# A change to a kernel

A Trainium2 kernel in raw Bass. Each change is traced through the code before it is run; then its result is given, and at the end why.

## The inputs

From the reference program:

~~~python
kernel_name = 'mk_sandwich_d1_jaxref_r4_401f01'
_drawn_inputs = setup_inputs
def setup_inputs(seed: int=0):
    np.random.seed(seed)
    _w = jnp.asarray
    def _L0_attn_setup():
        import jax, jax.numpy as jnp
        import numpy as np
        EMBED_DIM = 256
        NUM_HEADS = 16
        HEAD_DIM = EMBED_DIM // NUM_HEADS
        BATCH = 2
        SEQ = 512
        key = jax.random.key(seed)
        ks = jax.random.split(key, 9)
        f16 = jnp.float16
        def w(k):
            return (jax.random.normal(k, (EMBED_DIM, EMBED_DIM), dtype=jnp.float32) * 0.02).astype(f16)
        def b(k):
            return (jax.random.normal(k, (EMBED_DIM,), dtype=jnp.float32) * 0.02).astype(f16)
        hidden = (jax.random.normal(ks[0], (BATCH, SEQ, EMBED_DIM), dtype=jnp.float32) * 0.5).astype(f16)
        return {'hidden_states': hidden, 'wq': w(ks[1]), 'bq': b(ks[2]), 'wk': w(ks[3]), 'bk': b(ks[4]), 'wv': w(ks[5]), 'bv': b(ks[6]), 'wo': w(ks[7]), 'bo': b(ks[8])}
    _L0_attn_in = _L0_attn_setup()
    def _L0_ffn_setup():
        import jax, jax.numpy as jnp
        import numpy as np
        D, F, E, K = (256, 688, 8, 2)
        key = jax.random.key(seed)
        k0, k1, k2, k3, k4 = jax.random.split(key, 5)
        s = 0.02
        x = jax.random.normal(k0, (2, 128, D), jnp.float32)
        Ws = jax.random.normal(k1, (D, E), jnp.float32) * s
        bs = jnp.zeros((E,), jnp.float32)
        Wg = jax.random.normal(k2, (E, D, F), jnp.float32) * s
        Wu = jax.random.normal(k3, (E, D, F), jnp.float32) * s
        Wd = jax.random.normal(k4, (E, F, D), jnp.float32) * s
        return {'x': x, 'Ws': Ws, 'bs': bs, 'Wg': Wg, 'Wu': Wu, 'Wd': Wd}
    _L0_ffn_in = _L0_ffn_setup()
    _d = {'L0_attn_hidden_states': _L0_attn_in['hidden_states'], 'L0_attn_wq': _L0_attn_in['wq'], 'L0_attn_bq': _L0_attn_in['bq'], 'L0_attn_wk': _L0_attn_in['wk'], 'L0_attn_bk': _L0_attn_in['bk'], 'L0_attn_wv': _L0_attn_in['wv'], 'L0_attn_bv': _L0_attn_in['bv'], 'L0_attn_wo': _L0_attn_in['wo'], 'L0_attn_bo': _L0_attn_in['bo'], 'L0_ffn_Ws': _L0_ffn_in['Ws'], 'L0_ffn_bs': _L0_ffn_in['bs'], 'L0_ffn_Wg': _L0_ffn_in['Wg'], 'L0_ffn_Wu': _L0_ffn_in['Wu'], 'L0_ffn_Wd': _L0_ffn_in['Wd']}
    _x0 = _d['L0_attn_hidden_states']
    _d['L0_attn_hidden_states'] = jax.random.normal(jax.random.fold_in(jax.random.key(seed), 1), (8, 512, 256), dtype=_x0.dtype)
    del _x0
    return _d
def setup_inputs(seed=0):
    import zlib
    import numpy as np
    out = dict(_drawn_inputs(seed))
    spreads = {'L0_ffn_bs': (0.0, 0.1)}
    factors = {}
    for name, (base, spread) in spreads.items():
        noise = np.random.default_rng([zlib.crc32(name.encode()), seed]).standard_normal(out[name].shape)
        drawn = base * np.exp(spread * noise) if base else spread * noise
        out[name] = jnp.asarray(drawn.astype(out[name].dtype))
    for name, factor in factors.items():
        out[name] = (out[name] * factor).astype(out[name].dtype)
    return out
~~~

## The kernel

This version passes the check below. Parts that the changes do not touch are left out, as marked.

~~~python
from contextlib import ExitStack
import concourse.bass as bass
from concourse import mybir
ALU = mybir.AluOpType
ACT = mybir.ActivationFunctionType
AX = mybir.AxisListType
F32 = mybir.dt.float32
F16 = mybir.dt.float16
BF16 = mybir.dt.bfloat16
U32 = mybir.dt.uint32
P = 128
B, T, D = 8, 512, 256
H, HD = 16, 16
KD = D // P
QT = T // P
G, J = 4, 4
NT = B * QT
E, F = 8, 688
FC = -(-F // P)
FR = F - (FC - 1) * P
TILES_OF = ((0,), (1, 3), (2,))
FILLS = [(j, tiles) for tiles in TILES_OF for j in range(J)]
S_FILLS = [((j + J // 2) % J, tiles) for tiles in ((2, 0), (1,), (3,)) for j in range(J)]
CUTS = len(TILES_OF)
NF = len(FILLS)
def width(key_tiles):
    return sum(T - P * kt for kt in key_tiles)
P_COL = {(kt, j): sum(width(tiles) for _, tiles in FILLS[:i]) + width(tiles[:m])
         for i, (j, tiles) in enumerate(FILLS) for m, kt in enumerate(tiles)}
P_COLS = sum(width(tiles) for _, tiles in FILLS)
TOP = 2
TS = 2 * P
REGION = B * T + TS
TILES = (TOP * B * T + E * (TS - 1)) // TS
SPARE_TILES = TILES - TOP * B * T // TS
ROWS = E * REGION + (SPARE_TILES + 1) * TS
RESULTS = TOP * B * T + (E + SPARE_TILES + 1) * TS
W = D + 4
GU_UP = (FC - 1) * P
GU_LAST = 2 * GU_UP
GU = GU_LAST + P // 2 + FR
PV_LAG = 7
LN_EPS = 1e-5
LN_EPS16 = 2.0 ** -24 * 168
WSCALE = 256.0
HSCALE = 64.0
MASK = -10000.0
INV_SCALE = float(HD) ** 0.5
def hold(eng, sem, value, spare):
    eng.wait_ge(sem, value)
    eng.sem_inc(spare, 1)
class Chain:
    def __init__(self, eng, sem, spare):
        self.eng, self.sem, self.spare, self.base, self.n = eng, sem, spare, 0, 0
    def link(self, ins):
        ins.then_inc(self.sem, 1)
        self.n += 1
        hold(self.eng, self.sem, self.base + self.n, self.spare)
    def mark(self, ins):
        ins.then_inc(self.sem, 1)
        self.n += 1
    def settle(self):
        hold(self.eng, self.sem, self.base + self.n, self.spare)
    def rebase(self, base):
        self.base, self.n = base, 0
def build(nc, x, wq, wk, wv, wo, bq, bk, bv, bo, ws, bs, wg, wu, wd, out):
    x1_dram = nc.dram_tensor("x1_rows", [NT * P, D], F16).ap()
    xs_dram = nc.dram_tensor("dispatch_rows", [ROWS, W // 2], F32).ap()
    ys_dram = nc.dram_tensor("expert_rows", [RESULTS, D], F32).ap()
    outer = ExitStack()
    with outer:
        def sb(stack, name, shape, dt):
            return stack.enter_context(nc.sbuf_tensor(name, shape, dt))
        def sem(name):
            return outer.enter_context(nc.semaphore(name))
        spare = sem("spare")
        bank = [outer.enter_context(nc.psum_tensor(f"bank{i}", [P, 512], F32)) for i in range(8)]
        keep = {
            "ident": sb(outer, "ident", [P, P], F16),
            "gu": [sb(outer, f"gu_part{i}", [P, E * KD * GU], F16) for i in range(2)],
            "wd": [sb(outer, f"wd_part{i}", [P, E * FC * D], F16) for i in range(2)],
# ... lines 82 to 94 left out
def scatter_rows(gp, keep, xs_dram, part, parts):
    n = TOP * QT
    for i in range(part * n // parts, (part + 1) * n // parts):
        t, r = i // TOP, i % TOP
        gp.indirect_dma_start(
            out=xs_dram[:, :], in_=keep["rows"][:, t, r, :], in_offset=None,
            out_offset=bass.IndirectOffsetOnAxis(ap=keep["slot"][:, t, r:r + 1], axis=0),
        ).then_inc(keep["scattered"], 16)
def attention(nc, sb, sem, spare, bank, keep, x, wq, wk, wv, wo, bq, bk, bv, bo, ws, bs, wg, wu, wd,
              x1_dram, xs_dram):
    x_v = x.rearrange("b (t p) d -> b p t d", p=P)
    x1_v = x1_dram.rearrange("(b t p) d -> b p t d", t=QT, p=P)
    ident = keep["ident"]
    stack = ExitStack()
    with stack:
        wq_sb = sb(stack, "wq_sb", [P, KD, G, P], F16)
        wk_sb = sb(stack, "wk_sb", [P, KD, G, P], F16)
        wv_sb = sb(stack, "wv_sb", [P, KD, D], F16)
        wo_sb = sb(stack, "wo_sb", [P, KD, D], F16)
        bq16 = sb(stack, "bq16", [P, G], F16)
        bk16 = sb(stack, "bk16", [P, G], F16)
# ... lines 116 to 124 left out
        before = sb(stack, "before", [P, P], F16)
# ... lines 126 to 156 left out
        both = sb(stack, "both", [P, QT, E], F16)
# ... lines 158 to 168 left out
        S_BANK, ST_BANK = (bank[0], bank[1]), (bank[2], bank[3])
        PV_BANK, Q_BANK, K_BANK, M_BANK = bank[4], bank[5], bank[6], bank[7]
        M16 = M_BANK[:, :].bitcast(F16)
        spares = pT[:, 0:(SPARE_TILES + 1) * (TS // P) * W].rearrange("p (e t w) -> p e t w", t=TS // P, w=W)
        OUT = PV_BANK[:, :].rearrange("p (t j c) -> p t j c", t=QT, j=J)
        LOGITS = K_BANK[:, 0:QT * E].rearrange("p (t e) -> p t e", t=QT)
        RANKS = K_BANK[:, 64:64 + QT * E].rearrange("p (t e) -> p t e", t=QT)
        TOTAL = K_BANK[:, 128:128 + E]
# ... lines 177 to 179 left out
        pool_const = sem("pool_const")
        const_ready = sem("const_ready")
        zero_ready = sem("zero_ready")
        bias_ready = sem("bias_ready")
        var_ready = sem("var_ready")
        veps_ready = sem("veps_ready")
        std_ready = sem("std_ready")
        cen_ready = sem("cen_ready")
        rstd_ready = sem("rstd_ready")
        xn_ready = sem("xn_ready")
        v_out = sem("v_out")
        q_filled, q_taken = sem("q_filled"), sem("q_taken")
        k_filled, k_taken = sem("k_filled"), sem("k_taken")
        m_filled, m_taken = sem("m_filled"), sem("m_taken")
        s_mm = sem("s_mm")
        s_max = sem("s_max")
        st_mm = sem("st_mm")
        p_ready = sem("p_ready")
        pv_mm = sem("pv_mm")
        att_out = sem("att_out")
        x1_ready = sem("x1_ready")
        xn2_ready = sem("xn2_ready")
        x1_out = sem("x1_out")
        both_ready = sem("both_ready")
        dif_ready = sem("dif_ready")
        e1_ready = sem("e1_ready")
        slot_ready = sem("slot_ready")
        cut_ready = sem("cut_ready")
        ids_ready = sem("ids_ready")
        spare_ready = sem("spare_ready")
        copy_ready = sem("copy_ready")
        zeros_out = sem("zeros_out")
        dve_chain = sem("dve_chain")
        ws_chain = sem("ws_chain")
        y16_ready = sem("y16_ready")
        piece_in = [sem(f"piece_in{j}") for j in range(2)]
        hi_ready = sem("hi_ready")
        scaled_ready = sem("scaled_ready")
        lo_ready = sem("lo_ready")
        LAST = G * B - 1
        AT_Q, AT_K, AT_V, AT_MAXIMA = (1, 2), (3, 4), 5, (6, 7)
        AT_ATT_T, AT_NEXT_T, AT_Y, AT_XN2_T = ((0, 7), (0, 8)), ((0, 10), (0, 11)), ((1, 0), (1, 2)), (2, 11)
        AT_LOGITS, AT_RANKS = (3, 1), (3, 8)
        VALUES_AT = {8: (0, 1), 9: (2, 3), 10: (4, 5), 11: (6,)}
        LATE_AT = {0: (7,), 2: (8, 9), 3: (10, 11)}
        AT_TAKE_ATT, AT_TAKE_V = 4, 7
        AT_NEXT_NORM = ((0, 0), (0, 1), (0, 1), (0, 2), (0, 3), (0, 5), (0, 6))
        AT_FINISH = ((1, 1), (1, 3), (1, 4), (1, 5), (1, 6), (1, 7), (1, 8), (1, 9),
                     (2, 0), (2, 1), (2, 2), (2, 3), (2, 4), (2, 5), (2, 6), (2, 7), (2, 8), (2, 9))
        AT_ROUTE = ((3, 2), (3, 3), (3, 3), (3, 4), (3, 5), (3, 6))
        AT_SLOTS = ((3, 9), (3, 10), (3, 11), (3, 11))
        AT_SCATTER = ((0, 1), (0, 2), (1, 0), (1, 2))
        def uses_of():
            q, k, m = [], [], [("xnT", 0)]
            for g in range(G - 1):
                q.append(("q", g))
                k.append(("k", g))
                m.append(("v", g))
            q.append(("max", 0))
            for b in range(B + 1):
                for g in range(G):
                    grp, chain = G * b + g, b > 0
                    project = grp + 3 <= LAST
                    if chain and g == 1:
                        k.append(("y0", b - 1))
                        m.append(("y1", b - 1))
                    if chain and g == 3:
                        k.append(("logits", b - 1))
                    if project:
                        q.append(("q", grp + 3))
                        k.append(("k", grp + 3))
                        m.append(("v", grp + 3))
                    if grp + 1 <= LAST:
                        q.append(("max", grp + 1))
                    if chain and g == 0:
                        m.append(("attT", b - 1))
                    if g == 0 and b < B - 1:
                        m.append(("xnT", b + 1))
                    if chain and g == 2:
                        m.append(("xn2T", b - 1))
                    if chain and g == 3:
                        k.append(("ranks", b - 1))
            return {key: n for bank_uses in (q, k, m) for n, key in enumerate(bank_uses)}
        USE = uses_of()
        PIECES = 3 * E
        EARLY = 6
        PIECES_AT = {(b, g): tuple(range(EARLY + 2 * (G * b + g), min(EARLY + 2 * (G * b + g) + 2, PIECES)))
                     for b in range(B) for g in range(G)}
        def stage_of(n):
            which = n % 3
            if which == 1:
                return stage[n % 2][:, :]
            return stage[n % 2][:, 0:KD * F]
        def landed(n):
            return sum(16 * (2 if m % 3 == 1 else 1) for m in range(n % 2, n + 1, 2))
        def places(n, part):
            e, which = n // 3, n % 3
            if which == 1:
                return ((keep["wd"][part][:, e * (FC * D):(e + 1) * (FC * D)], stage_of(n)),)
            dst = keep["gu"][part][:, e * (KD * GU):(e + 1) * (KD * GU)].rearrange("p (k c) -> p k c", k=KD)
            src = stage_of(n).rearrange("p (k f) -> p k f", k=KD)
            at, last_at = (0, GU_LAST) if which == 0 else (GU_UP, GU_LAST + P // 2)
            return ((dst[:, :, at:at + GU_UP], src[:, :, 0:GU_UP]),
                    (dst[:, :, last_at:last_at + FR], src[:, :, GU_UP:F]))
        with nc.Block() as block:
            @block.sync
            def _(sp):
                def load_x(dst, b, signal):
                    sp.dma_start(dst[:, :, :], x_v[b, :, :, :]).then_inc(signal, 16)
                def load_piece(n):
# ... lines 290 to 292 left out
                    if which == 1:
# ... lines 294 to 296 left out
                        sp.dma_start(st[0:FR, (FC - 1) * D:FC * D], wd[e, (FC - 1) * P:F, :]).then_inc(signal, 16)
                    else:
                        sp.dma_start(stage_of(n).rearrange("p (k f) -> p k f", k=KD),
                                     (wg, None, wu)[which][e, :, :].rearrange("(k p) f -> p k f", p=P)
                                     ).then_inc(signal, 16)
                def batch(b):
                    first = EARLY + 2 + 2 * G * b
                    def pieces(lo, hi):
                        for n in range(first + lo, min(first + hi, PIECES)):
                            load_piece(n)
                    pieces(0, 2)
                    if b < B - 2:
                        sp.wait_ge(xn_ready, b + 2)
                        load_x(x_sb, b + 2, x_in)
                    pieces(2, 4)
                    if b:
                        sp.wait_ge(x1_ready, b)
                        sp.dma_start(x1_v[b - 1, :, :, :], x1[:, :, :]).then_inc(x1_out, 16)
                    load_x(xr_sb, b, xr_in)
                    pieces(4, 2 * G)
                sp.sem_inc(x1_out, 16)
                load_x(x_sb, 0, x_in)
                for dst, src in ((wq_sb[:, :, :, :], wq), (wk_sb[:, :, :, :], wk), (wv_sb[:, :, :], wv),
                                 (wo_sb[:, :, :], wo), (bq16[:, :], bq), (bk16[:, :], bk),
                                 (bv_sb[:, :], bv.partition_broadcast(P)),
                                 (bo_sb[:, :], bo.partition_broadcast(P)),
# ... lines 323 to 342 left out
            def _(pool):
# ... lines 344 to 347 left out
                ch.link(gp.memset(ones[:, :], 1.0))
                any_f = dict(allow_small_or_imprecise_dtypes=True)
                ch.link(gp.iota(spare_ids[:, :, :], [[TS, SPARE_TILES + 1], [1, TS // P]],
                                base=TOP * B * T + E * TS, channel_multiplier=TS // P, **any_f))
                ch.link(gp.iota(ids[:, :, :], [[TOP * P, QT], [1, TOP]], base=0, channel_multiplier=TOP, **any_f))
                pool.sem_inc(ids_ready, 1)
                ch.link(gp.iota(iota8[:, :], [[1, E]], base=0, channel_multiplier=0,
                                allow_small_or_imprecise_dtypes=True))
                ch.link(gp.iota(keep["fill"][:, :], [[REGION, E]], base=0, channel_multiplier=0,
                                allow_small_or_imprecise_dtypes=True))
                ch.link(gp.iota(keep["first"][:, :], [[REGION, E]], base=0, channel_multiplier=0,
                                allow_small_or_imprecise_dtypes=True))
                for part in keep["gu"]:
                    ch.link(gp.memset(part[:, :].rearrange("p (r c) -> p r c", c=GU)[:, :, GU_LAST + FR:GU_LAST + P // 2],
                                      0.0))
                ch.link(gp.memset(ident[:, :], 0.0))
                ch.link(gp.affine_select(out=ident[:, :], in_=ident[:, :], compare_op=ALU.not_equal, fill=1.0,
                                         base=0, pattern=[[-1, P]], channel_multiplier=1))
                ch.link(gp.memset(before[:, :], 0.0))
# ... lines 367 to 377 left out
                def rsqrt(n):
                    pool.wait_ge(var_ready, n + 1)
                    gp.tensor_scalar(veps[:, :], mv[:, :, 1], LN_EPS16, None, ALU.add).then_inc(veps_ready, 1)
                    pool.wait_ge(veps_ready, n + 1)
                    gp.tensor_tensor(std[:, :], veps[:, :], power[:, 0, :], ALU.pow).then_inc(std_ready, 1)
                    pool.wait_ge(std_ready, n + 1)
                    gp.tensor_tensor(rstd[:, :], std[:, :], power[:, 1, :], ALU.pow).then_inc(rstd_ready, 1)
                def low_part(n):
                    pool.wait_ge(scaled_ready, n + 1)
                    for (dst, src), (high, _) in zip(places(n, 1), places(n, 0)):
                        last = gp.tensor_tensor(dst, src, high, ALU.subtract)
                    last.then_inc(lo_ready, 1)
                def cut(grp, c):
                    pool.wait_ge(p_ready, NF * grp + J * (c + 1) + 2)
                    tiles = TILES_OF[c]
                    at = P_COL[tiles[0], 0]
                    banks = pT[:, at:at + J * width(tiles)].rearrange("p (j n) -> p j n", j=J)
                    for kt in tiles:
                        at = P_COL[kt, 0] - P_COL[tiles[0], 0]
                        diagonal = banks[:, :, at:at + P]
                        last = gp.affine_select(out=diagonal, in_=diagonal, compare_op=ALU.is_ge, fill=0.0, base=0,
                                                pattern=[[0, J], [1, P]], channel_multiplier=-1)
                    last.then_inc(cut_ready, 1)
                def batch(b):
                    first, in_last, scattering = b == 0, b == B - 1, b >= 2
                    for g in range(G):
                        for c in range(CUTS):
                            at = (g, c)
                            if at == (0, 0) and not in_last:
                                rsqrt(1 if first else 3 * b - 1)
                            cut(G * b + g, c)
                            if at == (1, 1) and not first:
                                rsqrt(3 * b - (1 if in_last else 0))
                            if at == (2, 0) and not first:
                                rsqrt(3 * b + 1 - (1 if in_last else 0))
                            if c < len(PIECES_AT[b, g]):
                                low_part(PIECES_AT[b, g][c])
                            if at in AT_SCATTER and scattering:
                                if at == AT_SCATTER[0]:
                                    pool.wait_ge(slot_ready, b - 1)
                                    pool.wait_ge(copy_ready, b - 1)
                                scatter_rows(gp, keep, xs_dram, AT_SCATTER.index(at), len(AT_SCATTER))
# ... lines 420 to 430 left out
            def _(act):
# ... lines 432 to 437 left out
                def take_xnT(b):
                    act.wait_ge(m_filled, USE["xnT", b] + 1)
                    sc.activation(xnT[:, :, :], m16, ACT.Copy).then_inc(m_taken, 1)
                def take_q(grp):
                    act.wait_ge(q_filled, USE["q", grp] + 1)
                    sc.activation(qT[:, grp % G, :], Q_BANK[:, :], ACT.Identity, bias=bq_sb[:, grp % G:grp % G + 1]
                                  ).then_inc(q_taken, 1)
                def take_k(grp):
                    act.wait_ge(k_filled, USE["k", grp] + 1)
                    sc.activation(kT[:, grp % G, :], K_BANK[:, :], ACT.Identity, bias=bk_sb[:, grp % G:grp % G + 1]
                                  ).then_inc(k_taken, 1)
                def take_q_max(grp):
                    act.wait_ge(q_filled, USE["max", grp] + 1)
                    sc.activation(qT[:, grp % G, :], Q_BANK[:, :], ACT.Copy).then_inc(q_taken, 1)
                def high_part(n):
                    act.wait_ge(piece_in[n % 2], landed(n))
                    for dst, src in places(n, 0):
                        last = sc.activation(dst, src, ACT.Copy, scale=WSCALE)
                    last.then_inc(hi_ready, 1)
                def scale_stage(n):
                    act.wait_ge(hi_ready, n + 1)
                    sc.activation(stage_of(n), stage_of(n), ACT.Copy, scale=WSCALE).then_inc(scaled_ready, 1)
                def take_attT(b):
                    act.wait_ge(m_filled, USE["attT", b] + 1)
                    sc.activation(attT[:, :, :], m16, ACT.Copy).then_inc(m_taken, 1)
                def take_xn2T(b):
                    act.wait_ge(m_filled, USE["xn2T", b] + 1)
                    sc.activation(attT[:, :, :], m16, ACT.Copy).then_inc(m_taken, 1)
                def copy_rows(b):
                    act.wait_ge(xn2_ready, b + 1)
                    sc.activation(rows16[:, :, 1, 0:D], xn2, ACT.Copy).then_inc(copy_ready, 1)
                def weight(b):
                    act.wait_ge(dif_ready, b + 1)
                    sc.activation(e1[:, :], dif[:, :], ACT.Exp).then_inc(e1_ready, 1)
                def batch(b, first, in_last):
                    for g in range(G):
                        grp = G * b + g
                        for i, (j, tiles) in enumerate(FILLS):
                            lo, hi = P_COL[tiles[0], j], P_COL[tiles[0], j] + width(tiles)
                            act.wait_ge(st_mm, NF * grp + i + 1)
                            act.wait_ge(pv_mm, NF * grp + i + 1)
                            sc.activation(pT[:, lo:hi], ST_BANK[i % 2][:, 0:hi - lo], ACT.Exp,
                                          scale=1.0 / INV_SCALE).then_inc(p_ready, 1)
                            if i == AT_Q[1] + 1 and grp + 3 <= LAST:
                                take_q(grp + 3)
                            if i == AT_K[1] + 1 and grp + 3 <= LAST:
                                take_k(grp + 3)
                            if i == AT_MAXIMA[1] + 1 and grp < LAST:
                                take_q_max(grp + 1)
                            if (g, i) == (0, 9) and not first:
                                take_attT(b - 1)
                            if (g, i) == (0, 11) and not in_last:
                                take_xnT(b + 1)
                            if (g, i) == (3, 0) and not first:
                                take_xn2T(b - 1)
                            if (g, i) == (3, 2) and not first:
                                copy_rows(b - 1)
                            if (g, i) == (3, 5) and not first:
                                weight(b - 1)
                            if i in (3, 7) and i // 4 < len(PIECES_AT[b, g]):
                                high_part(PIECES_AT[b, g][i // 4])
                            if i in (4, 8) and i // 4 <= len(PIECES_AT[b, g]):
                                scale_stage(PIECES_AT[b, g][i // 4 - 1])
# ... lines 501 to 519 left out
            def _(dve):
# ... lines 521 to 531 left out
                HALVES = (range(QT // 2), range(QT // 2, QT))
                def norm_stats(src, half):
                    for t in HALVES[half]:
                        last = v.bn_stats(stats[:, t, :], src[:, t, :])
                    if half:
                        ch.mark(last)
                def norm_moments(n):
                    ch.settle()
                    for t in range(QT):
                        last = v.bn_aggr(mv[:, t, :], stats[:, t, :])
                    last.then_inc(var_ready, 1)
                def norm_centre(src, n, half):
                    if half == 0:
                        dve.wait_ge(var_ready, n + 1)
                    for t in HALVES[half]:
                        last = v.tensor_scalar(cen[:, t, :], src[:, t, :], mv[:, t, 0:1], None, ALU.subtract)
                    if half:
                        last.then_inc(cen_ready, 1)
                def norm_scale(dst, n, half):
                    if half == 0:
                        dve.wait_ge(cen_ready, n + 1)
                        dve.wait_ge(rstd_ready, n + 1)
                    for t in HALVES[half]:
                        last = v.tensor_scalar(dst[:, t, :], cen[:, t, :], rstd[:, t:t + 1], None, ALU.mult)
                    return last
                def take_v(grp):
# ... lines 558 to 560 left out
                    v.tensor_copy(v16[:, :, :], M_BANK[:, 0:QT * J * HD].rearrange("p (t c) -> p t c", t=QT)
                                  ).then_inc(m_taken, 1)
                    dve.wait_ge(m_taken, USE["v", grp] + 1)
                    g = grp % G
                    for t in range(QT):
# ... lines 566 to 569 left out
                def maxima(grp, g, i):
                    j, tiles = S_FILLS[i]
                    at = 0
                    dve.wait_ge(s_mm, NF * grp + i + 1)
                    for qt in tiles:
                        n = P * (qt + 1)
                        last = v.tensor_tensor_reduce(
                            out=unused[:, i % 2, at:at + n], in0=S_BANK[i % 2][:, at:at + n], in1=mask[:, T - n:T],
                            scale=-1.0, scalar=3.0e38, op0=ALU.add, op1=ALU.min,
                            accum_out=nmax[:, g % 2, qt, 32 * j + HD:32 * j + HD + 1])
                        at += n
                    last.then_inc(s_max, 1)
                def take_att(grp, g):
                    dve.wait_ge(pv_mm, NF * (grp + 2))
                    o = PV_BANK[:, :].rearrange("p (t j c) -> p t j c", t=QT, j=J)
                    ch.link(v.reciprocal(rden[:, :, :], o[:, :, :, HD]))
                    for t in range(QT):
                        last = v.tensor_tensor(att[:, t, 64 * g:64 * (g + 1)].rearrange("p (j d) -> p j d", j=J),
                                               o[:, t, :, 0:HD],
                                               rden[:, t, :].unsqueeze(2).broadcast_to([P, J, HD]), ALU.mult)
                    last.then_inc(att_out, 1)
                def take_y(b, half):
                    filled, taken, source = ((k_filled, k_taken, K_BANK), (m_filled, m_taken, M_BANK))[half]
                    dve.wait_ge(filled, USE[f"y{half}", b] + 1)
                    v.tensor_copy(y[:, 2 * half:2 * half + 2, :], source[:, :].rearrange("p (t d) -> p t d", t=2)
                                  ).then_inc(taken, 1)
                def bias_y(b):
                    dve.wait_ge(k_taken, USE["y0", b] + 1)
                    dve.wait_ge(m_taken, USE["y1", b] + 1)
                    for t in range(QT):
                        last = v.tensor_tensor(y[:, t, :], y[:, t, :], bo_sb[:, :], ALU.add)
                    last.then_inc(y16_ready, 1)
                def add_x(b):
                    ch.settle()
                    dve.wait_ge(xr_in, 16 * b + 16)
                    dve.wait_ge(x1_out, 16 * b + 16)
                    v.tensor_tensor(x1[:, :, :], xr_sb[:, :, :], y[:, :, :], ALU.add).then_inc(x1_ready, 1)
# ... lines 607 to 640 left out
                def route(b, at):
                    if at == 0:
                        dve.wait_ge(k_filled, USE["logits", b] + 1)
                        v.tensor_tensor(logit[:, :, :], LOGITS, bs_sb[:, :].unsqueeze(1).broadcast_to([P, QT, E]),
                                        ALU.add).then_inc(k_taken, 1)
                    elif at == 1:
                        dve.wait_ge(k_taken, USE["logits", b] + 1)
                        for t in range(QT):
                            last = v.max(top[:, t, :], logit[:, t, :])
# ... lines 650 to 669 left out
                def slots(b, at):
                    if at == 0:
                        dve.wait_ge(k_filled, USE["ranks", b] + 1)
                        ch.mark(v.tensor_tensor(row[:, :, :], RANKS,
                                                keep["fill"][:, :].unsqueeze(1).broadcast_to([P, QT, E]), ALU.add))
                        dve.wait_ge(e1_ready, b + 1)
                        ch.mark(v.tensor_scalar(den[:, :], e1[:, :], 1.0, None, ALU.add))
                    elif at == 1:
                        ch.settle()
                        v.tensor_tensor(keep["fill"][:, :], keep["fill"][:, :], TOTAL, ALU.add).then_inc(k_taken, 1)
                        v.reciprocal(wts[:, :, 0], den[:, :])
                        for r in range(TOP):
# ... lines 682 to 696 left out
                def next_norm(b, n, at, first=False):
# ... lines 698 to 705 left out
                    elif at in (5, 6):
                        if at == 5 and not first:
                            dve.wait_ge(m_filled, USE["xnT", b - 1] + 1)
                        last = norm_scale(xn, n, at - 5)
                        if at == 6:
                            last.then_inc(xn_ready, 1)
                def batch(b, first, in_last):
                    for g in range(G):
                        grp = G * b + g
                        ahead = grp + 2 <= LAST
                        if ahead:
                            dve.wait_ge(q_filled, USE["max", grp] + 1)
                        for i in range(NF):
                            if ahead:
                                maxima(grp + 2, (g + 2) % G, i)
                            if i == AT_TAKE_ATT and not (first and g == 0):
                                if g == 1 and not first:
                                    dve.wait_ge(m_filled, USE["attT", b - 1] + 1)
                                take_att(grp - 1, (g - 1) % G)
                            for n, at in enumerate(AT_NEXT_NORM):
                                if at == (g, i) and not in_last:
                                    next_norm(b + 1, 1 if first else 3 * b - 1, n)
                            for n, at in enumerate(AT_FINISH):
                                if at == (g, i) and not first:
                                    finish(b - 1, 3 * b - (1 if in_last else 0), n)
                            for n, at in enumerate(AT_ROUTE):
                                if at == (g, i) and not first:
                                    route(b - 1, n)
                            for n, at in enumerate(AT_SLOTS):
                                if at == (g, i) and not first:
                                    slots(b - 1, n)
                            if i == AT_TAKE_V and grp + 3 <= LAST:
                                take_v(grp + 3)
                for at in range(len(AT_NEXT_NORM)):
                    next_norm(0, 0, at, first=True)
                dve.wait_ge(bias_ready, 2)
                dve.wait_ge(w_in, 16 * 10)
# ... lines 743 to 750 left out
                for n in range(3):
                    src = ws_f if n == 0 else ws_r
                    wch.link(v.tensor_copy(ws_part[:, :, n, :], src[:, :, :]))
                    if n < 2:
# ... lines 755 to 765 left out
            def _(pe):
                mm = nc.tensor.matmul
                def transpose4(key, src, halves):
                    if 0 in halves:
                        pe.wait_ge(m_taken, USE[key])
                    for k in halves:
                        for t in range(QT):
                            last = nc.tensor.transpose(M16[:, T * k + P * t:T * k + P * (t + 1)],
                                                       src[:, t, P * k:P * (k + 1)], ident[:, :])
                    if KD - 1 in halves:
                        last.then_inc(m_filled, 1)
                def project_q(grp, k):
                    if k == 0:
                        pe.wait_ge(q_taken, USE["q", grp])
                    last = mm(Q_BANK[:, :], wq_sb[:, k, grp % G, :], xnT[:, k, :], start=(k == 0), stop=(k == KD - 1))
                    if k == KD - 1:
                        last.then_inc(q_filled, 1)
                def project_k(grp, k):
                    if k == 0:
                        pe.wait_ge(k_taken, USE["k", grp])
                    last = mm(K_BANK[:, :], wk_sb[:, k, grp % G, :], xnT[:, k, :], start=(k == 0), stop=(k == KD - 1))
                    if k == KD - 1:
                        last.then_inc(k_filled, 1)
                def project_v(grp):
                    g = grp % G
                    pe.wait_ge(m_taken, USE["v", grp])
                    for t in range(QT):
                        for k in range(KD):
                            last = mm(M_BANK[:, 64 * t:64 * (t + 1)], xnT[:, k, P * t:P * (t + 1)],
                                      wv_sb[:, k, 64 * g:64 * (g + 1)], start=(k == 0), stop=(k == KD - 1))
                    last.then_inc(m_filled, 1)
                def scores_qk(g, i):
                    (j, tiles), at = S_FILLS[i], 0
                    for qt in tiles:
                        n = P * (qt + 1)
                        last = mm(S_BANK[i % 2][:, at:at + n], qT[32 * j:32 * j + 32, g, P * qt:P * (qt + 1)],
                                  kT[32 * j:32 * j + 32, g, 0:n], start=True, stop=True)
                        at += n
                    last.then_inc(s_mm, 1)
                def scores_kq(g, i):
                    (j, tiles), at = FILLS[i], 0
                    for kt in tiles:
                        n = T - P * kt
                        last = mm(ST_BANK[i % 2][:, at:at + n], kT[32 * j:32 * j + 32, g, P * kt:P * (kt + 1)],
                                  qT[32 * j:32 * j + 32, g, P * kt:T], start=True, stop=True)
                        at += n
                    last.then_inc(st_mm, 1)
                def add_maxima(grp, half):
                    g = grp % G
                    if half == 0:
                        pe.wait_ge(s_max, NF * (grp + 1))
                        pe.wait_ge(q_taken, USE["max", grp])
                        mm(Q_BANK[:, :], ident[:, :], qT[:, g, :], start=True, stop=False)
                    else:
                        for t in range(QT):
                            last = mm(Q_BANK[:, P * t:P * (t + 1)], nmax[:, g % 2, t, :], ident[:, :],
                                      start=False, stop=(t == QT - 1))
                        last.then_inc(q_filled, 1)
                def values(grp, i):
                    g = grp % G
                    j, tiles = FILLS[i]
                    if i == 0 and grp:
                        pe.wait_ge(att_out, grp)
                    if i == 0:
                        pe.wait_ge(v_out, grp + 1)
                    if j == 0:
                        pe.wait_ge(cut_ready, CUTS * grp + i // J + 1)
                    for kt in tiles:
                        for qt in range(kt, QT):
                            at = P_COL[kt, j] + P * (qt - kt)
                            last = mm(OUT[:, qt, j, 0:HD + 1], pT[:, at:at + P], va[:, g, kt, j, :],
                                      start=(i == 0 and qt == 0), stop=(i == NF - 1 and qt == QT - 1))
                    last.then_inc(pv_mm, 1)
                def project_out(b, half):
                    filled, taken, target = ((k_filled, k_taken, K_BANK), (m_filled, m_taken, M_BANK))[half]
                    pe.wait_ge(m_taken, USE["attT", b] + 1)
                    pe.wait_ge(taken, USE[f"y{half}", b])
                    for t in (2 * half, 2 * half + 1):
                        for k in range(KD):
                            last = mm(target[:, D * (t % 2):D * (t % 2 + 1)], attT[:, k, P * t:P * (t + 1)],
                                      wo_sb[:, k, :], start=(k == 0), stop=(k == KD - 1))
                    last.then_inc(filled, 1)
                def logits(b):
                    pe.wait_ge(m_taken, USE["xn2T", b] + 1)
                    pe.wait_ge(k_taken, USE["logits", b])
                    for t in range(QT):
                        for s in range(3 * KD):
                            last = mm(LOGITS[:, t, :], attT[:, s // 3, P * t:P * (t + 1)], ws_part[:, s // 3, s % 3, :],
                                      start=(s == 0), stop=(s == 3 * KD - 1))
                    last.then_inc(k_filled, 1)
                def ranks(b):
                    pe.wait_ge(both_ready, b + 1)
                    pe.wait_ge(k_taken, USE["ranks", b])
                    for t in range(QT):
                        for s in range(t + 1):
                            mm(RANKS[:, t, :], (before if s == t else ones)[:, :], both[:, s, :],
                               start=(s == 0), stop=(s == t))
                    for s in range(QT):
                        last = mm(TOTAL, ones[:, :], both[:, s, :], start=(s == 0), stop=(s == QT - 1))
                    last.then_inc(k_filled, 1)
                def batch(b, first, in_last):
                    for g in range(G):
                        grp = G * b + g
                        ahead, project, chain = grp + 2 <= LAST, grp + 3 <= LAST, not first
                        pe.wait_ge(q_taken, USE["max", grp] + 1)
                        if ahead:
                            pe.wait_ge(q_taken, USE["q", grp + 2] + 1)
                            pe.wait_ge(k_taken, USE["k", grp + 2] + 1)
                        for i in range(NF):
                            pe.wait_ge(p_ready, NF * grp + i + 1)
                            scores_kq(g, i)
                            if ahead:
                                pe.wait_ge(s_max, NF * (grp + 2) + i - 1)
                                scores_qk((g + 2) % G, i)
                            if grp:
                                for n in LATE_AT.get(i, ()):
                                    values(grp - 1, n)
                            for n in VALUES_AT.get(i, ()):
                                values(grp, n)
                            if project:
                                if i == AT_Q[0] and g == 1:
                                    pe.wait_ge(m_taken, USE["xnT", b + 1] + 1)
                                if i in AT_Q:
                                    project_q(grp + 3, AT_Q.index(i))
                                if i in AT_K:
                                    project_k(grp + 3, AT_K.index(i))
                                if i == AT_V:
                                    project_v(grp + 3)
                            if i in AT_MAXIMA and grp < LAST:
                                add_maxima(grp + 1, AT_MAXIMA.index(i))
                            if chain:
                                if (g, i) == AT_ATT_T[0]:
                                    pe.wait_ge(att_out, grp)
                                if (g, i) in AT_ATT_T:
                                    transpose4(("attT", b - 1), att, (AT_ATT_T.index((g, i)),))
                                if (g, i) in AT_Y:
                                    project_out(b - 1, AT_Y.index((g, i)))
                                if (g, i) == AT_XN2_T:
                                    pe.wait_ge(xn2_ready, b)
                                    transpose4(("xn2T", b - 1), xn2, range(KD))
                                if (g, i) == AT_LOGITS:
                                    logits(b - 1)
                                if (g, i) == AT_RANKS:
                                    ranks(b - 1)
                            if not in_last:
                                if (g, i) == AT_NEXT_T[0]:
                                    pe.wait_ge(xn_ready, b + 2)
                                if (g, i) in AT_NEXT_T:
                                    transpose4(("xnT", b + 1), xn, (AT_NEXT_T.index((g, i)),))
                pe.wait_ge(const_ready, 1)
                pe.wait_ge(xn_ready, 1)
                transpose4(("xnT", 0), xn, range(KD))
                pe.wait_ge(w_in, 16 * 10)
                pe.wait_ge(m_taken, USE["xnT", 0] + 1)
                def first_scores(grp):
                    pe.wait_ge(k_taken, USE["k", grp] + 1)
                    for i in range(NF):
                        n = NF * grp + i
                        if n >= 2:
                            pe.wait_ge(s_max, n - 1)
                        scores_qk(grp, i)
                for g in range(G - 1):
                    for k in range(KD):
                        project_q(g, k)
                    for k in range(KD):
                        project_k(g, k)
                    project_v(g)
                pe.wait_ge(q_taken, USE["q", G - 2] + 1)
                first_scores(0)
                for half in range(2):
                    add_maxima(0, half)
                first_scores(1)
                for b in range(B):
                    batch(b, b == 0, b == B - 1)
                for at in sorted(LATE_AT):
                    for n in LATE_AT[at]:
# ... lines 942 to 946 left out
                pe.wait_ge(xn2_ready, B)
                transpose4(("xn2T", B - 1), xn2, range(KD))
                logits(B - 1)
                ranks(B - 1)
def experts(nc, sb, sem, spare, bank, keep, x1_all, x1_in, x1_dram, xs_dram, ys_dram):
    NTILE = TILES
    PAIRS = (NTILE - 1) // 2
    UNROLL = 4
    TAIL = [(i // 2, i % 2) for i in range(2 * PAIRS, NTILE)]
    TT = TS // P
    CP = FC // 2
    M_MAX = B * T // TS
    ident, gu_part, wd_part = keep["ident"], keep["gu"], keep["wd"]
    stack = ExitStack()
    with stack:
# ... lines 962 to 988 left out
        G_BANK, U_BANK, Y_BANK = bank[0:3], bank[3:6], bank[6:8]
# ... lines 990 to 1007 left out
        def block_of(n):
            if n < CP - 1:
                return slice(0, P), n, slice(0, 2 * TS), G_BANK[n][:, :], U_BANK[n][:, :]
            c = CP - 1
            if n == c:
                return slice(0, P), c, slice(0, TS), G_BANK[c][:, 0:TS], G_BANK[c][:, TS:2 * TS]
            both = U_BANK[c][:, 0:TS]
            return slice(0, FR), c, slice(TS, 2 * TS), both[0:FR, :], both[P // 2:P // 2 + FR, :]
        NB = CP + 1
        def rows_of(dram, row):
            return dram[bass.ds(row, TS), :].rearrange("(t p) d -> p t d", p=P)
        with nc.Block() as block:
            @block.sync
            def _(sp):
                def load(h, j):
                    row = sp.value_load(table[0:1, 0, bass.ds(2 * h + j, 1)], min_val=0, max_val=ROWS - TS)
                    sp.dma_start(xin[j][:, :, :], rows_of(xs_dram, row)).then_inc(xin_in[j], 16)
# ... lines 1025 to 1035 left out
                def reload(h, j):
                    hold(sp, xT_mm, 2 * h + j + 1, spare)
                    hold(sp, taken, 2 * h + j + 1, spare)
                    load(h + 1, j)
# ... lines 1040 to 1045 left out
            def _(pool):
                gp = nc.gpsimd
                any_f = dict(allow_small_or_imprecise_dtypes=True)
                gp.iota(iota_m[:, :], [[TS, M_MAX]], base=0, channel_multiplier=0, **any_f).then_inc(consts, 1)
                gp.iota(iota_i[:, :], [[1, NTILE]], base=0, channel_multiplier=0, **any_f).then_inc(consts, 1)
# ... lines 1051 to 1054 left out
                def store(h, j):
                    hold(pool, y_ready, 2 * h + j + 2, spare)
                    for t in range(TT):
                        gp.indirect_dma_start(
                            out=ys_dram[:, :], in_=y_sb[j][:, t, :], in_offset=None,
                            out_offset=bass.IndirectOffsetOnAxis(ap=dest[j][:, t:t + 1], axis=0),
                        ).then_inc(ys_out[j], 16)
# ... lines 1062 to 1071 left out
                def take_xT(i, j):
                    act.wait_ge(xT_mm, i + 1)
                    sc.activation(xT[j][:, :, :], XT16.rearrange("p (k t) -> p k t", k=KD), ACT.Copy
                                  ).then_inc(xT_ready, 1)
                def tile(i, j, is_last):
                    def silu(n):
                        rows, c, cols, gate, _ = block_of(n)
                        act.wait_ge(up_mm, NB * i + n + 1)
                        sc.activation(act_g[rows, c, cols], gate, ACT.Silu, scale=1.0 / WSCALE
                                      ).then_inc(silu_ready, 1)
                    def high(n):
                        rows, c, cols, _, _ = block_of(n)
                        act.wait_ge(hid_ready, NB * i + n + 1)
                        act.wait_ge(down_mm, i + 1)
                        sc.activation(h1[rows, c, cols], hid[rows, c, cols], ACT.Copy).then_inc(h1_ready, 1)
# ... lines 1087 to 1134 left out
                    def hidden(n):
                        rows, c, cols, _, other = block_of(n)
                        dve.wait_ge(silu_ready, NB * i + n + 1)
                        v.scalar_tensor_tensor(hid[rows, c, cols], other, HSCALE / WSCALE, act_g[rows, c, cols],
                                               ALU.mult, ALU.mult).then_inc(hid_ready, 1)
                    def low(n):
                        rows, c, cols, _, _ = block_of(n)
                        dve.wait_ge(h1_ready, NB * i + n + 1)
                        v.tensor_tensor(h2[rows, c, cols], hid[rows, c, cols], h1[rows, c, cols], ALU.subtract
                                        ).then_inc(h2_ready, 1)
# ... lines 1145 to 1165 left out
            def _(pe):
                mm = nc.tensor.matmul
                def transpose_rows(h, j):
                    pe.wait_ge(xin_in[j], 16 * h + 16)
                    for k in range(KD):
                        for t in range(TT):
                            last = nc.tensor.transpose(XT16[:, TS * k + P * t:TS * k + P * (t + 1)],
                                                       xin16[j][:, t, P * k:P * (k + 1)], ident[:, :])
                    last.then_inc(xT_mm, 1)
# ... lines 1175 to 1192 left out
                def expert_of(i):
                    return pe.value_load(table[0:1, 1, bass.ds(i, 1)], min_val=0, max_val=E - 1)
# ... lines 1195 to 1214 left out
                def tile(h, j, is_last, expert):
                    i = 2 * h + j
                    col_gu, col_d = expert * (KD * GU), expert * (FC * D)
                    pe.wait_ge(xT_ready, i + 1)
                    for c in range(CP):
                        up(i, j, c, col_gu)
                    if not is_last:
                        pe.wait_ge(silu_ready, NB * i + 1)
                        transpose_rows(h + j, 1 - j)
                    pe.wait_ge(y_ready, i + 1)
                    return down(i, col_d, is_last)
# ... lines 1226 to 1228 left out
                LOOPS = (NTILE - 1) // UNROLL
# ... lines 1230 to 1236 left out
def combine(nc, sb, sem, spare, x1_all, x1_in, ys_dram, out):
    TT = 2
    N = NT // TT
    RING = 4
# ... lines 1241 to 1267 left out
                def load(h, r):
                    sp.dma_start(ys[r][:, :, :], ys_v[RING * h + r, :, :, :]).then_inc(ys_in[r], 16)
                def store(h, r):
                    hold(sp, fin, RING * h + r + 3, spare)
                    sp.dma_start(out_v[RING * h + r, :, :, :], res[r % 2][:, :, :]).then_inc(stored[r % 2], 16)
# ... lines 1273 to 1286 left out
            def _(pool):
                gp = nc.gpsimd
                gp.memset(eps[:, :], LN_EPS).then_inc(eps_ready, 1)
                pool.sem_inc(fin, 2)
                pool.wait_ge(x1_in, 16)
                with pool.Fori(0, N // 2) as h:
                    for j in range(2):
                        n = 2 * h + j
                        pool.wait_ge(stored[j], 16 * h + 16)
                        pool.wait_ge(nrm_ready, n + 1)
                        gp.tensor_tensor(res[j][:, :, :], nrm[j][:, :, :], x1_all[:, bass.ds(n * TT, TT), :],
                                         ALU.add).then_inc(fin, 1)
# ... lines 1299 to 1301 left out
                def root(h, r):
                    act.wait_ge(var_ready, RING * h + r + 1)
                    nc.scalar.activation(std[r][:, :], mv[r][:, :, 1], ACT.Sqrt, bias=eps[:, 0:1]).then_inc(std_ready, 1)
                def normalise(h, r):
                    n, j = RING * h + r, r % 2
                    act.wait_ge(shift_ready, n + 1)
                    act.wait_ge(fin, n + 1)
                    for t in range(TT):
                        last = nc.scalar.activation(nrm[j][:, t, :], total[r][:, t, :], ACT.Identity,
                                                    bias=shift[r][:, t:t + 1], scale=rstd[r][:, t:t + 1])
                    last.then_inc(nrm_ready, 1)
# ... lines 1313 to 1360 left out
_OUT = ("out_0", (B, T, D), "float32")
def kernel(**inputs):
# ... lines 1363 to 1366 left out
    def by_head(w):
        w = w.T.reshape(KD, P, G, J, HD)
        r = np.zeros((KD, P, G, J, 32), w.dtype)
        r[..., :HD] = w
        return np.ascontiguousarray(r.reshape(KD, P, G, P).transpose(1, 0, 2, 3))
    def bias_by_head(b, fill):
        r = np.zeros((G, J, 32), b.dtype)
        r[..., :HD] = b.reshape(G, J, HD)
        r[..., HD] = fill
        return np.ascontiguousarray(r.reshape(G, P).T)
    def by_slice(w):
        return np.ascontiguousarray(w.T.reshape(KD, P, D).transpose(1, 0, 2))
# ... lines 1379 to 1388 left out
    args = [nc.dram_tensor(k, v.shape, mybir.dt.from_np(v.dtype), kind="ExternalInput").ap()
            for k, v in arrays.items()]
    out = nc.dram_tensor(_OUT[0], _OUT[1], mybir.dt.from_np(np.dtype(_OUT[2])), kind="ExternalOutput").ap()
# ... lines 1392 to 1395 left out
~~~

## The check

Each version is built for the chip and then run in the instruction-level simulator with its race detector on. The run must end, and the outputs must be finite and agree with the reference within bounds. A version can fail by a data race, a semaphore race, a deadlock, NaN or inf, wrong values, a read of memory that it has not written, or a refusal by the build. The simulator fills memory that was never written with NaN and refuses most reads of bytes that still belong to an earlier tile.

## Change 1, to the kernel above

~~~diff
--- before.py
+++ after.py
@@ -222,6 +222,7 @@
         AT_LOGITS, AT_RANKS = (3, 1), (3, 8)
         VALUES_AT = {8: (0, 1), 9: (2, 3), 10: (4, 5), 11: (6,)}
         LATE_AT = {0: (7,), 2: (8, 9), 3: (10, 11)}
+        AT_WARM_M, AT_WARM_K, WARM = 4, 7, 3
         AT_TAKE_ATT, AT_TAKE_V = 4, 7
         AT_NEXT_NORM = ((0, 0), (0, 1), (0, 1), (0, 2), (0, 3), (0, 5), (0, 6))
         AT_FINISH = ((1, 1), (1, 3), (1, 4), (1, 5), (1, 6), (1, 7), (1, 8), (1, 9),
@@ -863,6 +864,10 @@
                     for s in range(QT):
                         last = mm(TOTAL, ones[:, :], both[:, s, :], start=(s == 0), stop=(s == QT - 1))
                     last.then_inc(k_filled, 1)
+                def keep_warm(target, n):
+                    for _ in range(n):
+                        mm(target[:, :], ident[:, :], wo_sb[:, :, :].rearrange("p k d -> p (k d)"),
+                           start=True, stop=True)
                 def batch(b, first, in_last):
                     for g in range(G):
                         grp = G * b + g
@@ -893,6 +898,24 @@
                                     project_v(grp + 3)
                             if i in AT_MAXIMA and grp < LAST:
                                 add_maxima(grp + 1, AT_MAXIMA.index(i))
+                            if i == AT_WARM_M and g != 1:
+                                if project:
+                                    pe.wait_ge(m_taken, USE["v", grp + 3])
+                                keep_warm(M_BANK, WARM)
+                            if i == AT_WARM_K and project:
+                                pe.wait_ge(k_taken, USE["k", grp + 3] + 1)
+                            if i == AT_WARM_K and not project and g:
+                                pe.wait_ge(k_taken, USE[("y0" if g < G - 1 else "logits"), b - 1] + 1)
+                            if i >= AT_WARM_K and not (chain and g == 3 and i > AT_WARM_K):
+                                keep_warm(K_BANK, WARM)
+                            if i == AT_WARM_K + 2 and chain and g == 3:
+                                pe.wait_ge(m_taken, USE["v", grp + 3] + 1 if project else USE["xn2T", b - 1] + 1)
+                            if i >= AT_WARM_K + 2 and chain and g == 3:
+                                keep_warm(M_BANK, WARM)
+                            if i == 0 and g == 0 and b > 1:
+                                pe.wait_ge(k_taken, USE["ranks", b - 2] + 1)
+                            if i == 0 and (g != 1 or not chain):
+                                keep_warm(K_BANK, WARM)
                             if chain:
                                 if (g, i) == AT_ATT_T[0]:
                                     pe.wait_ge(att_out, grp)
~~~

### Trace

1. Hunks in order.
   - Hunk 1 adds `AT_WARM_M, AT_WARM_K, WARM = 4, 7, 3`, which are constants only.
   - Hunk 2 adds `keep_warm(target, n)`: n matmuls over a full bank (128 x 512 fp32), stationary `ident`, moving `wo_sb`, with no increment.
   - Hunk 3, in PE `batch`, adds `keep_warm` on M_BANK (i = 4, and i >= 9 when g = 3) and on K_BANK (i = 0 and i >= 7). It also adds waits on `m_taken` and `k_taken`. No semaphore is incremented by new code.

2. Operands. `wo_sb` is [128, 2, 256] fp16, and "p k d -> p (k d)" is contiguous, giving 512 columns. `ident` is [128, 128] fp16. The output is 512 fp32 = 2048 bytes = one bank, the limit the Trainium skill's PSUM page gives. Are both written before use? PE has passed `pe.wait_ge(const_ready, 1)` and `pe.wait_ge(w_in, 16 * 10)` before `batch`. `wo_sb` is fourth in the printed load list, and the same w_in wait is what guards it for `project_out`. Both names live through the block. Legal and initialised.

3. Written bits. Each dummy has `start=True`, so it clears and then sets the bank's bits. Does any real group rely on older bits in K or M? `project_k`, `project_v`, `project_out`, `logits` and `ranks` each open their groups with `start=(k == 0)` or `s == 0`, and transposes overwrite. The danger is a dummy inside an open group. K groups span i = 3, 4, and K dummies run at i = 0 and i >= 7. The M transposes at (0,7),(0,8) and (0,10),(0,11) have only K dummies between them, since M dummies at i >= 9 need g = 3. At i = 4 `project_k` finishes before the M dummy. No accumulation is cut.

4. M dummy at i = 4, g in {0, 2, 3}, project true. The wait is `m_taken >= USE["v", grp + 3]`, meaning every earlier M use is taken.
   - b = 0, g = 0: the order is xnT0, v0, v1, v2, v3, so USE of v3 is 4 and four takes are needed. The last is take_v(2).
   - Middle, b = 3, g = 3: the previous use is xn2T(2), filled at (2,11) and taken by ACT after exp (3,0).
   - g = 2: the previous use is v(grp+2), filled at (1,5) and taken by DVE at (1,7).

   `project_v` at i = 5 waits for the same value, so the wait only moves one i earlier. Does a producer need PE past i = 4? Those takes hang on fills already issued and on exp or maxima of earlier i. No cycle.

5. M dummy at i = 4 with project false: grp 30 and 31, no wait.
   - grp 31 (b = 7, g = 3): the last use is xn2T(6). `logits` at (3,1) waited `m_taken >= USE["xn2T", b] + 1`, so this is closed.
   - grp 30 (g = 2): the last use is y1(6), filled at (1,2) and read by `take_y(6, 1)` on DVE. What orders that read before (2,4)? At grp 29, i = 11, PE waits `s_max >= NF * (grp + 2) + i - 1` = 382. That is the completion of maxima(31, 9), issued by DVE at (1,9). `bias_y` waits `m_taken` for y1 on DVE. If it is issued before (1,9), then the read, that wait, the maxima increment and the PE wait form a chain.

   Which finish step holds `bias_y` is left out. `AT_FINISH` begins (1,1), (1,3), (1,4), one step after each fill at (1,0), (1,2). The Pool's `rsqrt(3 * b - 1)` at (1,1) needs moments computed after `bias_y`. It sits before the Pool's `cut` (1,2), which feeds `values(29, 8)` at (2,2) through `cut_ready >= CUTS * grp + 3`. For j = 0, i = 8, the wait is `cut_ready >= 90`.

6. Is that second path real? `LATE_AT` gives values(grp-1, 8) at i = 2 of grp 30, and FILLS[8] has j = 0, so PE waits `cut_ready >= CUTS*29 + 8//4 + 1 = 90`. That is Pool's cut(29, 2), issued after rsqrt(20) at (1,1). rsqrt(20) waits `var_ready >= 21`, which finish(6, 20) produces after `bias_y`'s wait on y1. PE passes this at (2,2), before (2,4). The printed lines close the access, given that finish's first norm normalises y-derived data.

7. K dummies at i >= 7, project true. PE first waits `k_taken >= USE["k", grp + 3] + 1`. k(grp+3) was filled at i = 4, and ACT takes it after exp 5. PE at i = 7 already needs p_ready for exp 5 (offset of two, as in `cut`), so the wait is short. The next K fill after this is y0 at (1,0), k in the next group, or ranks at (3,8). When g = 3 and chain holds, the condition stops dummies for i > 7, so ranks(b-1) is never overwritten. At (3,7) the dummy precedes ranks.

8. K dummies with project false, b = 7.
   - g = 1: k_taken >= y0(6)+1, where y0 is the last fill.
   - g = 2: the same value, still the last fill.
   - g = 3: logits(6)+1, filled at (3,1) and taken by route at 0, DVE (3,2).

   All keys exist, because k gets y0 and logits for b-1 = 6. g = 0 always has project, since grp 28 + 3 = 31.

9. K dummy at i = 0.
   - b = 0, g = 0: PE waited `k_taken >= USE["k", 2] + 1` at the loop head under `ahead`.
   - g = 1 with chain is excluded, and y0 is filled there afterwards.
   - g = 2, 3: the preceding group's i = 7 wait covers the last K use, and logits comes later, at (3,1).
   - b = 1, g = 0: batch 0 ran no ranks; its (3,7) wait covers k(6).
   - b > 1, g = 0: the last use is ranks(b-2), filled in batch b-1. The wait is `USE["ranks", b-2] + 1`.

   Does that take cover the RANKS read as well? RANKS is read under `ch.mark` in slots step 0. Step 1 runs `ch.settle()` and then reads TOTAL with `.then_inc(k_taken, 1)`. Both reads are covered.

10. Deadlock at that wait? In passing code PE meets the same threshold in `project_k` at (0,3), because USE k(4b+3) follows ranks(b-2). Moving it to i = 0 holds back scores i = 1..2 and values 8, 9. The slots step 1 is DVE (3,10) of batch b-1. It needs s_mm from PE (3,10), ranks, and e1 from ACT (3,5), all issued earlier. No cycle.

11. M dummies at g = 3, i >= 9, chain. PE waits for v(grp+3)+1, taken at DVE (3,7), or for xn2T(6)+1 in the last batch. DVE's wait for ranks comes at (3,9), after (3,7), and PE filled ranks at (3,8). The next M fill is v at (0,5), or the tail's attT. Free.

12. Semaphore race? m_taken and k_taken are raised by ACT and DVE. Take n+1 needs fill n+1, which PE issues only after waiting for take n. Each new threshold is therefore met by one increment. The next writer of the bank is PE itself, whose matmuls complete in program order.

13. Weighing. Every dummy falls in a window between a take and the next fill. The riskiest access is the unguarded M dummy at grp 30, i = 4, against `take_y(6, 1)`. It is closed by `cut_ready >= 90` at (2,2) through rsqrt, and by the s_max wait at (1,11), with `finish` partly unseen. Results are untouched because the dummy values are always overwritten under `start=True` or by transposes. The forecast is a pass.

Verdict before the run: it passes the check (chance of passing: 89 in 100).

### Result

The version passed the check. It also gave the right result on a Trainium2 chip.

## Why change 1 passed

A near version failed with a data race:

~~~text
PsumBankConflict: PSUM bank conflict (core 0): DVE READ(bank6) and the earlier PE WRITE(bank6) both use PSUM bank 6, partitions 0-31, and nothing orders them: the earlier instruction is PE instruction #993 and engine DVE is only synchronized with PE instructions through #982.
Prior Instruction I-6236 :  PE Matmult out=[dt.float32@bank6_set:[[512, 128], [1, 512]]] in=[dt.float16@wo_sb_set:[[512, 128], [1, 512]], dt.float16@ident_set:[[128, 128], [1, 128]]] start_tensor_calc=True stop_tensor_calc=True tile_size=(128, 128) tile_position=(0, 0) 
[cut]
~~~

From that version to this one:

~~~diff
--- before.py
+++ after.py
@@ -903,9 +903,16 @@
                                     pe.wait_ge(m_taken, USE["v", grp + 3])
                                 keep_warm(M_BANK, WARM)
-                            if i >= AT_WARM_K:
-                                if i == AT_WARM_K and project:
-                                    pe.wait_ge(k_taken, USE["k", grp + 3] + 1)
-                                if (g, i) != AT_RANKS or not chain:
-                                    keep_warm(K_BANK, WARM)
+                            if i == AT_WARM_K and project:
+                                pe.wait_ge(k_taken, USE["k", grp + 3] + 1)
+                            if i == AT_WARM_K and not project and g:
+                                pe.wait_ge(k_taken, USE[("y0" if g < G - 1 else "logits"), b - 1] + 1)
+                            if i >= AT_WARM_K and not (chain and g == 3 and i > AT_WARM_K):
+                                keep_warm(K_BANK, WARM)
+                            if i == AT_WARM_K + 2 and chain and g == 3:
+                                pe.wait_ge(m_taken, USE["v", grp + 3] + 1 if project else USE["xn2T", b - 1] + 1)
+                            if i >= AT_WARM_K + 2 and chain and g == 3:
+                                keep_warm(M_BANK, WARM)
+                            if i == 0 and g == 0 and b > 1:
+                                pe.wait_ge(k_taken, USE["ranks", b - 2] + 1)
                             if i == 0 and (g != 1 or not chain):
                                 keep_warm(K_BANK, WARM)
~~~

The K bank after `ranks` is the easiest place to break. `ranks(b - 1)` fills bank 6 at (3, 8). DVE then reads `RANKS` at (3, 9) and `TOTAL` at (3, 10), and only the second read raises `k_taken`. A dummy in that window hits a bank still being read.

`not (chain and g == 3 and i > AT_WARM_K)` keeps K dummies out of it. The next one, at i = 0 of g = 0, first waits `k_taken >= USE["ranks", b - 2] + 1`. That count is raised by the `TOTAL` read, the later of DVE's two reads, so it covers both reads.

The near version skipped only `AT_RANKS`, so it issued dummies at (3, 9) to (3, 11), and at (0, 0) without the ranks wait. Its message names a DVE read of bank 6 against a PE write fed by `wo_sb` and `ident`. The pair is likely `RANKS` against the third (3, 9) dummy. If #982 is the `scores_qk` of (3, 9), then eight `values` matmuls make 983 to 990, and the third dummy is #993.

The rule comes from the message and from the PSUM page of the Trainium skill: two engines on one bank and quadrant must be ordered. The new (3, 9) wait on `m_taken` likewise guards the M dummies.

The trace in hindsight. The forecast was right. Steps 7 and 9 decided it: no K dummy after (3, 7) under chain, then the ranks wait, whose count covers both reads.

Step 7, "The next K fill after this is y0 at (1,0), k in the next group, or ranks at (3,8)": false, since after g = 2 under chain it is `logits` at (3, 1).

Step 10, "holds back scores i = 1..2 and values 8, 9": false. `project_k` at i = 3 follows that trip's scores and late values, so the earlier wait holds back scores 1 to 3, `project_q` at i = 1 and 2, and values 8 to 11. The absence of a cycle still follows.

Steps 5, 6 and 13 leaned on the partly unseen `finish`. The pass settles for the simulator that doubt about M at grp 30.

To carry over. When filler matmuls are added to a PSUM bank that other engines drain, check for each trip that the last fill's final read is counted and waited for before the filler, including fills read in several steps, such as `RANKS` then `TOTAL`.
